# A change to a kernel

A Trainium2 kernel in raw Bass. Each change is traced through the code before it is run; then its result is given, and at the end why.

## The inputs

The reference program's inputs, by name, type and shape:

~~~text
x: float32 [4, 512, 128]
ctx_1024: float32 [4, 77, 128]
mask_Bx1xSx1_fk0: float32 [4, 1, 512, 1]
L0_attn_W_attn: float32 [128, 256]
L0_attn_W_k2: float32 [128, 128]
L0_attn_W_proj: float32 [128, 128]
L0_xattn_gamma_x: float32 [128]
L0_xattn_beta_x: float32 [128]
L0_xattn_gamma_l: float32 [128]
L0_xattn_beta_l: float32 [128]
L0_xattn_Wq: float32 [128, 512]
L0_xattn_Wkv: float32 [128, 1024]
L0_xattn_Wo: float32 [512, 128]
L0_ffn_sim_matrix: float32 [128, 16]
L0_ffn_gates: float32 [16]
L0_ffn_q_proj: float32 [16, 128, 64]
L0_ffn_k_proj: float32 [16, 128, 64]
L0_ffn_v_proj: float32 [16, 128, 64]
L0_ffn_o_proj: float32 [16, 64, 128]
L1_attn_WQ: float32 [128, 128]
L1_attn_WK: float32 [128, 128]
L1_attn_WV: float32 [128, 128]
L1_attn_WO: float32 [128, 128]
L1_xattn_wq_w: float32 [128, 128]
L1_xattn_wq_b: float32 [128]
L1_xattn_wk_w: float32 [128, 128]
L1_xattn_wk_b: float32 [128]
L1_xattn_wv_w: float32 [128, 128]
L1_xattn_wv_b: float32 [128]
L1_xattn_out_w: float32 [128, 128]
L1_xattn_out_b: float32 [128]
L1_ffn_Wg_s: float32 [256, 128]
L1_ffn_Wu_s: float32 [256, 128]
L1_ffn_Wd_s: float32 [128, 256]
L1_ffn_Wg: float32 [8, 256, 128]
L1_ffn_Wu: float32 [8, 256, 128]
L1_ffn_Wd: float32 [8, 128, 256]
L1_ffn_Wr: float32 [8, 128]
L1_ffn_rb: float32 [8]
L2_attn_W_value: float32 [128, 128]
L2_attn_b_value: float32 [128]
L2_attn_W_off: float32 [128, 128]
L2_attn_b_off: float32 [128]
L2_attn_W_attn: float32 [128, 64]
L2_attn_b_attn: float32 [64]
L2_attn_W_out: float32 [128, 128]
L2_attn_b_out: float32 [128]
L2_attn_W_proj: float32 [128, 128]
L2_attn_b_proj: float32 [128]
L2_xattn_wq: float32 [128, 128]
L2_xattn_bq: float32 [128]
L2_xattn_wk: float32 [128, 128]
L2_xattn_bk: float32 [128]
L2_xattn_wv: float32 [128, 128]
L2_xattn_bv: float32 [128]
L2_xattn_wo: float32 [128, 128]
L2_xattn_bo: float32 [128]
L2_ffn_w_q: float32 [2048, 128]
L2_ffn_keys: float32 [8, 32, 2, 128]
L2_ffn_expert_down: float32 [1024, 128]
L2_ffn_expert_up: float32 [1024, 128]
L2_ffn_norm_w: float32 [128]
L3_attn_Wq: float32 [128, 128]
L3_attn_bq: float32 [128]
L3_attn_Wk: float32 [128, 128]
L3_attn_bk: float32 [128]
L3_attn_Wv: float32 [128, 128]
L3_attn_bv: float32 [128]
L3_xattn_Wq: float32 [128, 1024]
L3_xattn_Wk: float32 [128, 1024]
L3_xattn_Wv: float32 [128, 1024]
L3_xattn_Wk_ip: float32 [128, 1024]
L3_xattn_Wv_ip: float32 [128, 1024]
L3_xattn_Wo: float32 [1024, 128]
L3_xattn_bo: float32 [128]
L3_ffn_w_gate: float32 [352, 128]
L3_ffn_w_up: float32 [352, 128]
L3_ffn_w_down: float32 [128, 352]
~~~

## The kernel

This version passes the check below. Parts that the changes do not touch are left out, as marked.

~~~python
from contextlib import ExitStack, contextmanager
from dataclasses import dataclass
from typing import Callable, Optional
import numpy as np
import concourse.bass as bass
from concourse import mybir
F32 = mybir.dt.float32
BF16 = mybir.dt.bfloat16
I32 = mybir.dt.int32
ALU = mybir.AluOpType
ACT = mybir.ActivationFunctionType
AX_X = mybir.AxisListType.X
P = 128
B, T, D = 4, 512, 128
TJ = T // P
LC = 77
# ... lines 17 to 25 left out
def host_constants():
# ... lines 27 to 41 left out
    selmax = np.zeros((P, HEADS8 // 2, P), np.float32)
# ... lines 43 to 127 left out
    I = 352
# ... lines 129 to 151 left out
def pack(tiles):
    rows = max(a.shape[0] for a in tiles.values())
    columns, places, at = [], {}, 0
# ... lines 155 to 158 left out
        places[name] = (at, a.shape)
        at += flat.shape[1]
    return np.concatenate(columns, axis=1), places
def views(tile, places):
    out = {}
    for name, (at, shape) in places.items():
# ... lines 165 to 171 left out
        self.sem, self.base = sem, base
# ... lines 173 to 192 left out
        self.bank = banks
# ... lines 194 to 197 left out
        for total in totals.values():
# ... lines 199 to 204 left out
        at, self.next_load = self.next_load, self.next_load + n
        return [Signal(sem, 0) for sem in self.load_sems[at:at + n]]
    def new_stage(self):
        self.at = self.arena_start
    def tile(self, name, shape, dt=F32):
        width = int(np.prod(shape[1:])) * (2 if dt == BF16 else 4)
        self.n_tiles += 1
        t = self.nc.alloc_sbuf_tensor_at(f"{name}_s{self.index}_{self.n_tiles}", shape, dt, offset=self.at)
        self.at += (width + 31) // 32 * 32
        assert self.at <= self.arena_end, (name, self.at - self.arena_end)
        return t
def half(h):
    return slice(64 * (h % 2), 64 * (h % 2) + 64)
# ... lines 218 to 227 left out
def weave(tracks):
    heads = []
# ... lines 230 to 237 left out
        after = next(steps, None)
# ... lines 239 to 260 left out
    bank = s.bank
# ... lines 262 to 277 left out
        pe.transpose(bank[1][:, 0:LC], s.ctx[0:LC, :], s.w["ident"][0:LC, 0:LC]).then_inc(turned.sem, 1)
        yield 6
        pe.wait_ge(*mask_loaded)
        pe.transpose(bank[2][:, 0:TJ], s.mask_rows[0:TJ, :], s.w["ident"][0:TJ, 0:TJ]).then_inc(turned.sem, 1)
# ... lines 282 to 291 left out
def add_norm(s, branch, branch_ready, out=None):
    chain, var_ready, eps_added, rstd_ready, x_ready, turned, xT_ready, stored = s.signals(
        chain=1 + TJ, var_ready=TJ, eps_added=1, rstd_ready=1, x_ready=TJ, turned=1 if out is None else 0, xT_ready=1 if out is None else 0, stored=16 if out is not None else 0)
    x = s.x
    res, stats, mv, ve, rstd = s.res, s.stats, s.mv, s.ve, s.rstd
    bank = s.bank
    s.x_ready, s.xT_ready = x_ready(TJ), xT_ready(1)
    def vector(v):
# ... lines 300 to 310 left out
        for j in range(TJ):
            v.tensor_scalar(x[:, j, :], res[:, j, :], mv[:, j, 0:1], rstd[:, j:j + 1],
                            ALU.subtract, ALU.mult).then_inc(x_ready.sem, 1)
    def gpsimd(g):
        yield 2
        g.wait_ge(*var_ready(TJ))
        g.tensor_scalar(ve[:], mv[:, :, 1], EPS, None, ALU.add).then_inc(eps_added.sem, 1)
# ... lines 318 to 338 left out
def attention8_plan(KC, T1, D1=0.7, D2=0.65):
    plan = []
    ring = []
# ... lines 342 to 350 left out
        at = T1 + D1 * n
# ... lines 352 to 357 left out
    T2 = end
# ... lines 359 to 365 left out
        at = T2 + D2 * (4 * u + 4) + 1.0
# ... lines 367 to 370 left out
    plan.sort(key=lambda step: step[0])
    return plan, ring, plan[-1][0]
def attention8(s, wq, wk, wv, scale, causal=False, bq=None, bk=None, bv=None, rope=False, wo=None, first_wait=None):
    H, G, KC = HEADS8, HEADS8 // 4, TJ
    T1 = 16.0 if rope else 10.0
    plan, ring, end = attention8_plan(KC, T1)
    slot = {step: n for n, step in enumerate(ring)}
    x, x_ready, xT_ready = s.x, s.x_ready, s.xT_ready
    (qk_projected, v_projected, qk_biased, rotated, rope_chain, roped, keys_split, queries_split, v_ready, ring_ready, stacks_copied,
     scores_read, chain, max_split, max_turned, max_copied, first_rows, last_rows, st_ready, exp_done, exp_masked, pv_done, out_copied, out_turned,
     att_ready, att_turned, attT_ready, branch_ready) = s.signals(
        qk_projected=2, v_projected=1 if wv is not None else 0, qk_biased=2, rotated=2 if rope else 0, rope_chain=4 if rope else 0,
        roped=2 if rope else 0, keys_split=4, queries_split=4, v_ready=1, ring_ready=len(ring) - 1, stacks_copied=H, scores_read=H * TJ,
        chain=12 + G, max_split=2, max_turned=2, max_copied=2, first_rows=16 * 6, last_rows=16 * 6, st_ready=H * KC, exp_done=H * KC,
# ... lines 385 to 391 left out
    s.at = under_PT
# ... lines 393 to 397 left out
    nm = s.tile("nm", [P, 2, TJ, 2, 3, H // 4])
    nmT = s.tile("nmT", [3 * H // 2, 2, T], BF16)
    rden = s.tile("rden", [P, TJ, 4])
    junk = rest
    attT, oT = qk[:, 0, :], qk[:, 1, :]
    bank, vaug = s.bank, s.vaug
# ... lines 404 to 409 left out
    def turn_bank(u):
        return bank[slot[("turn", 0)] % 4] if u == 0 else bank[3]
    def freed(n):
        kind, u = ring[n]
        if kind == "turn":
            return max_copied(u + 1)
        return stacks_copied(u + 1) if kind == "stack" else scores_read(u + 1)
    def tensor(pe):
# ... lines 418 to 440 left out
        for t, kind, u in plan:
            yield t
            if (kind, u) in slot:
                n = slot[(kind, u)]
                if n >= 4:
                    pe.wait_ge(*freed(n - 4))
# ... lines 447 to 463 left out
            elif kind == "st":
                g, c, i = ST[u]
                h = 4 * g + i
                if u == 0:
                    pe.wait_ge(*first_rows(96))
                    pe.wait_ge(*scores_read(H * TJ))
# ... lines 470 to 502 left out
    def sync(sp):
        for t, kind, u in plan:
            yield t
            if kind == "spread":
                sp.wait_ge(*max_copied(u + 1))
                for o in range(2):
                    for w in range(3):
                        row = 64 * o + 6 * HD8 + w
                        at = 12 * o + 4 * w
                        sp.dma_start(QS[row:row + 1, 4 * u:4 * u + 4, :], nmT[at:at + 4, u, :]).then_inc((first_rows, last_rows)[u].sem, 16)
    def scalar(a):
        for q, bias in ((1, bk), (0, bq)):
# ... lines 515 to 518 left out
            else:
                a.activation(qk[:, q, :], bank[q][:], ACT.Identity, bias=bias).then_inc(qk_biased.sem, 1)
# ... lines 521 to 525 left out
        for c in range(KC):
            from_ = bank[2][:, c * P:(c + 1) * P] if wv is not None else x[:, c, :]
            ins = a.copy(vaug[:, c, :, 0:HD8], from_.rearrange("p (h d) -> p h d", h=H))
        ins.then_inc(v_ready.sem, 1)
        for t, kind, u in plan:
            yield max(t, 3)
            if kind == "copy":
# ... lines 533 to 535 left out
                if q == 1:
                    a.activation(KS[:, i, :], bank[n % 4][:], ACT.Identity, bias=s.w["maxrows"][:, 0:1]).then_inc(stacks_copied.sem, 1)
                else:
                    a.copy(QS[:, i, :], bank[n % 4][:]).then_inc(stacks_copied.sem, 1)
            elif kind == "rows":
                a.wait_ge(*max_turned(u + 1))
                a.copy(nmT[:, u, :], turn_bank(u)[0:3 * H // 2, :]).then_inc(max_copied.sem, 1)
            elif kind == "exp":
# ... lines 544 to 547 left out
                a.activation(PT[:, u // 4 % 2, i, q0_of(c):T], bank[u % 3][:, q0_of(c):T], ACT.Exp, scale=scale).then_inc(exp_done.sem, 1)
# ... lines 549 to 555 left out
    def split_up(eng, q, done):
        whole, left, part = qk[:, q, :], rest[:, q, :], parts[:, q, :, :]
        eng.tensor_copy(part[:, 0, :], whole).then_inc(done.sem, 1)
        eng.wait_ge(*done(1))
        eng.tensor_tensor(left, whole, part[:, 0, :], ALU.subtract).then_inc(done.sem, 1)
        yield
        eng.wait_ge(*done(2))
        eng.tensor_copy(part[:, 1, :], left).then_inc(done.sem, 1)
        eng.wait_ge(*done(3))
        eng.tensor_tensor(part[:, 2, :], left, part[:, 1, :], ALU.subtract).then_inc(done.sem, 1)
# ... lines 566 to 579 left out
    def vector(v):
        if rope:
            link = Chain(v, rope_chain)
            for q in (1, 0):
# ... lines 584 to 587 left out
                v.tensor_tensor(qk[:, q, :], qk[:, q, :], rest[:, q, :], ALU.add).then_inc(roped.sem, 1)
# ... lines 589 to 592 left out
        link = Chain(v, chain)
        for t, kind, u in plan:
            yield t
            if kind == "max":
                h, j = scores[u]
                n = slot[("score", u)]
                v.wait_ge(*ring_ready(counted[("score", u)]))
                if causal:
                    w = (j + 1) * P
                    if u >= 2:
                        v.wait_ge(*scores_read(u - 1))
                    v.tensor_tensor_reduce(junk[:, u % 2, 0:w], bank[n % 4][:, 0:w], s.w["causal"][:, T - w:T], 1.0, -3e38,
                                           ALU.add, ALU.max, mx[:, j, h:h + 1]).then_inc(scores_read.sem, 1)
                else:
                    v.tensor_reduce(mx[:, j, h:h + 1], bank[n % 4][:], AX_X, ALU.max).then_inc(scores_read.sem, 1)
            elif kind == "split":
                by_parity = lambda t_: t_.rearrange("p j (g o) -> p j o g", o=2)
                v.wait_ge(*scores_read(H * TJ // 2 * (u + 1)))
                heads = slice(H // 2 * u, H // 2 * (u + 1))
                m, m16 = mx[:, :, heads], nm16[:, :, heads]
                link(v.tensor_scalar(m, m, -1.0, None, ALU.mult))
                for w in range(3):
                    link(v.tensor_copy(m16, m))
                    ins = v.tensor_copy(nm[:, u, :, :, w, :], by_parity(m16))
                    if w < 2:
                        link(v.tensor_tensor(m, m, m16, ALU.subtract))
                ins.then_inc(max_split.sem, 1)
            elif kind == "att":
# ... lines 621 to 625 left out
                v.tensor_tensor(s.att[:, :, 4 * u * HD8:(4 * u + 4) * HD8].rearrange("p j (h d) -> p j h d", h=4), t_[:, :, :, 0:HD8],
                                rden[:].unsqueeze(3).to_broadcast([P, TJ, 4, HD8]), ALU.mult).then_inc(att_ready.sem, 1)
# ... lines 628 to 630 left out
def project_out(s, attT, n_in, wo, ready, branch_ready, at, bo=None):
# ... lines 632 to 644 left out
def l0_attn(s):
    scale = HD8 ** -0.5
    xT_ready, rest_loaded = s.xT_ready, s.rest_loaded
    attention, att_ready = attention8(s, s.w["wqk0"][:, 0:D], s.w["wqk0"][:, D:2 * D], None, scale, causal=True)
    G = HEADS8 // 4
# ... lines 650 to 666 left out
    bank = s.bank
    SUMS = bank[2]
    groups = [(c, g) for g in range(G) for c in range(TJ)]
    D1 = 1.3
    T1 = 9.0
    plan = []
    for n, (c, g) in enumerate(groups):
        at = T1 + D1 * n
        plan += [(at, "weights", n), (at + 1.0, "mask", n), (at + 2.2, "sums", n)]
        if c == TJ - 1:
            plan += [(at + 2.6, "gather", g), (at + 3.0, "turn", g), (at + 3.4, "add", g)]
    plan.sort(key=lambda step: step[0])
    end = plan[-1][0]
    def tensor(pe):
# ... lines 681 to 697 left out
        for t, kind, u in plan:
# ... lines 699 to 717 left out
            elif kind == "turn":
                pe.wait_ge(*sums_copied(u + 1))
                for j in range(TJ):
                    mm = pe.transpose(SUMS[:, j * P:(j + 1) * P], sumsT[:, j * P:(j + 1) * P], s.w["ident"][:])
# ... lines 722 to 729 left out
        for j in range(TJ):
            mm = pe.transpose(bank[0][:, j * P:(j + 1) * P], s.att[:, j, :], s.w["ident"][:])
        mm.then_inc(att_turned.sem, 1)
        for t in project_out(s, attT, 1, s.w["wo0"][:].unsqueeze(1), attT_ready(1), branch_ready, end + 4)(pe):
            yield t
    def scalar(a):
        yield 2
        a.wait_ge(*projected(2))
        a.activation(kaT[:], bank[1][:], ACT.Tanh, scale=0.5 * 0.02 * scale).then_inc(tanh_done.sem, 1)
        a.wait_ge(*projected(3))
        a.activation(ka[:].rearrange("p j d -> p (j d)"), bank[2][:], ACT.Tanh, scale=0.5 * 0.02 * scale).then_inc(tanh_done.sem, 1)
        yield 4
        a.wait_ge(*qa_ready(1))
        for h in range(4):
            a.activation(qaH[:, h, :], qaT[:], ACT.Copy, scale=s.w["headcol4"][:, h:h + 1]).then_inc(heads_masked.sem, 1)
        for t, kind, u in plan:
            yield t
            if kind == "gather":
                a.wait_ge(*sums_ready(TJ * (u + 1)))
                a.copy(sumsT[:], SUMS).then_inc(sums_copied.sem, 1)
        yield end + 3
        a.wait_ge(*att_turned(1))
        a.copy(attT[:, 0, :], bank[0][:]).then_inc(attT_ready.sem, 1)
    def gpsimd(g):
        yield 4
        g.wait_ge(*tanh_done(2))
        g.tensor_scalar(ka[:], ka[:], 0.5, 0.5, ALU.mult, ALU.add).then_inc(ka_ready.sem, 1)
        for i in range(G):
            g.tensor_scalar(kaG[:, i, :], kaT[:], s.w["quadhalf"][:, i:i + 1], s.w["quadhalf"][:, i:i + 1], ALU.mult, ALU.add).then_inc(kaT_ready.sem, 1)
    def vector(v):
        yield 1
        v.wait_ge(*rest_loaded)
        v.wait_ge(*att_ready)
        v.tensor_tensor(err[:], s.x_next[:], s.att[:], ALU.subtract).then_inc(errors_ready.sem, 1)
        v.wait_ge(*projected(1))
        v.tensor_scalar(z[:], bank[0][:], scale, None, ALU.mult).then_inc(z_ready.sem, 1)
        yield 2
        v.wait_ge(*z_ready(1))
        v.scalar_tensor_tensor(qaT[:], z[:], 0.02, z[:], ALU.mult, ALU.min).then_inc(qa_ready.sem, 1)
        yield 7
        v.wait_ge(*states_ready(1))
        v.tensor_tensor(state[:], bank[3][:, 0:(TJ - 1) * P].rearrange("p (c d) -> p c d", d=D),
                        s.w["headblock"][:].unsqueeze(1).to_broadcast([P, TJ - 1, D]), ALU.mult).then_inc(states_masked.sem, 1)
        for t, kind, u in plan:
            yield max(t, 7)
            if kind == "mask":
                v.wait_ge(*w_ready(u + 1))
                if u >= 3:
                    v.wait_ge(*sums_ready(u - 2))
                v.tensor_tensor(W[:, u % 3], bank[u % 2].rearrange("p (h t) -> p h t", h=4),
                                s.w["strict_upper"][:].unsqueeze(1).to_broadcast([P, 4, P]), ALU.mult).then_inc(w_masked.sem, 1)
            elif kind == "add":
                v.wait_ge(*sums_turned(u + 1))
                heads = s.att[:, :, 4 * u * HD8:(4 * u + 4) * HD8].rearrange("p j (h d) -> p j h d", h=4)
                v.tensor_tensor(heads, heads, SUMS.rearrange("p (j h e) -> p j h e", j=TJ, h=4)[:, :, :, 0:HD8], ALU.add).then_inc(sums_added.sem, 1)
        yield end + 1
        v.wait_ge(*sums_added(G))
        v.wait_ge(*earlier_ready(1))
        v.tensor_tensor(s.att[:, 1:TJ, :], s.att[:, 1:TJ, :], bank[3][:, P:T].rearrange("p (j d) -> p j d", d=P), ALU.add).then_inc(error_added.sem, 1)
    errors = Program(end + 5, tensor=tensor, scalar=scalar, vector=vector, gpsimd=gpsimd)
    return [attention, errors], branch_psum(s), branch_ready(1)
SCALE64 = 64 ** -0.5
def attend64(s, H, qT, kT, tail_at, NK, values, chunks, wo, at, ready, bo=None):
# ... lines 793 to 813 stand in the diff
        if m % NC == NC - 1:
            plan += [(b + D2 + 1.0, "evac", m // NC)]
    plan.sort(key=lambda step: step[0])
# ... lines 817 to 824 stand in the diff
    gap = s.tile("gap", [P, S, TJ, H])
    lowest = s.tile("lowest", [P, TJ, H]) if has_main else low[:, 0]
# ... lines 827 to 839 stand in the diff
            if kind == "score":
# ... lines 841 to 851 stand in the diff
                        mm = pe.matmul(tail_scores(u)[:, jj, :], qT[half(h), h // 2, jj * P:(jj + 1) * P], kT[half(h), h // 2, tail_at:NK],
# ... lines 853 to 878 stand in the diff
                    mm = pe.matmul(bank[2 + i % 2][half(o), :], values[0:rows, c, 2 * i + o, :], PT[0:rows, u % 2, o, :],
                                   start=(c == 0), stop=(c == NC - 1), tile_position=(0, 64 * o), skip_group_check=True)
                mm.then_inc(value_done.sem, 1)
        for t in project_out(s, attT, PAIRS, wo, pair_copied(PAIRS), branch_ready, end + 1, bo=bo)(pe):
            yield t
    def scalar(a):
# ... lines 885 to 911 stand in the diff
                    a.wait_ge(*value_done(u - 1))
                for o in range(2):
                    a.wait_ge(*st_ready(2 * u + o + 1))
# ... lines 915 to 921 stand in the diff
        link(v.memset(nm[:], 0.0))
# ... lines 923 to 951 stand in the diff
                v.tensor_copy(attT[:, u, :], bank[2 + u % 2]).then_inc(pair_copied.sem, 1)
    return Program(end + 5, tensor=tensor, scalar=scalar, vector=vector), branch_ready(1)
def l0_xattn(s):
    H = 8
    NK = LC + T
    x_ready, xT_ready = s.x_ready, s.xT_ready
    s.new_stage()
    qT = s.tile("qT0x", [P, H // 2, T])
    kT = s.tile("kT0x", [P, H // 2, NK])
    values = s.tile("values0x", [P, 5, H, 64])
    kept = s.at
    normal = s.tile("normal0", [P, 5, D])
    lnT = s.tile("lnT", [P, T])
    xnT = s.tile("xnT", [P, LC])
    rotk = s.tile("rotk", [P, H // 2, LC])
    stats = s.tile("stats0", [P, 5, 6])
    mv = s.tile("mv0", [P, 5, 2])
    ve = s.tile("ve0", [P, 5])
    rstd = s.tile("rstd0", [P, 5])
    (stats_ready, var_ready, eps_added, rstd_ready, normed, turned, scaled, projected, copied_a, copied_v, rope_parts) = s.signals(
        stats_ready=6, var_ready=5, eps_added=1, rstd_ready=1, normed=5, turned=2, scaled=2, projected=15, copied_a=8, copied_v=7,
        rope_parts=2)
    bank = s.bank
    toks = [(s.x[:, j, :], P) for j in range(TJ)] + [(s.ctx[0:LC, :], LC)]
    units = ([("kx", 0)] + [("q", g) for g in range(4)] + [("rotate", 0)] + [("kl", g) for g in range(4)] + [("v", j) for j in range(5)])
    T1, D1 = 9.0, 1.0
    end = T1 + D1 * len(units) + 1.0
    def tail(b):
        return b[:, 0:4 * LC].rearrange("p (g n) -> p g n", g=4)
    def copy_out(copy, negate, u, sem):
        form, g = units[u]
        b = bank[u % 4]
        if form == "q":
            ins = negate(qT[:, g, :], b[:])
        elif form == "kl":
            ins = copy(kT[:, g, 0:T], b[:])
        elif form == "kx":
            ins = copy(kT[:, :, T:NK], tail(b))
        else:
            n = toks[g][1]
            ins = copy(values[0:n, g, :, :], b[0:n, :].rearrange("p (h d) -> p h d", d=64))
        ins.then_inc(sem, 1)
    def tensor(pe):
        yield 6
        pe.wait_ge(*xT_ready)
        for i, (t_, n) in enumerate(toks):
            pe.wait_ge(*normed(i + 1))
            o = bank[0][:, i * P:(i + 1) * P] if i < 4 else bank[1][:, 0:LC]
            mm = pe.transpose(o, normal[0:n, i, :], s.w["ident"][0:n, 0:n])
            if i >= 3:
                mm.then_inc(turned.sem, 1)
        yield T1
        pe.wait_ge(*scaled(2))
        for u, (form, g) in enumerate(units):
            yield T1 + D1 * u
            if u >= 4:
                pe.wait_ge(*(copied_a if u % 2 == 0 else copied_v)(u // 2 - 1))
            b = bank[u % 4]
            if form == "q":
                mm = pe.matmul(b[:], s.w["wq0x"][:, g * P:(g + 1) * P], lnT[:], start=True, stop=True)
            elif form == "kl":
                mm = pe.matmul(b[:], s.w["wkv0x"][:, g * P:(g + 1) * P], lnT[:], start=True, stop=True)
            elif form == "kx":
                for i in range(4):
                    mm = pe.matmul(tail(b)[:, i, :], s.w["wkv0x"][:, i * P:(i + 1) * P], xnT[:], start=True, stop=True)
            elif form == "rotate":
                pe.wait_ge(*copied_a(1))
                for i in range(4):
                    mm = pe.matmul(tail(b)[:, i, :], s.w["rot64"][:], kT[:, i, T:NK], start=True, stop=True)
            elif g < 4:
                mm = pe.matmul(b[:], lnT[:, g * P:(g + 1) * P], s.w["wkv0x"][:, 512:1024], start=True, stop=True)
            else:
                mm = pe.matmul(b[0:LC, :], xnT[:], s.w["wkv0x"][:, 512:1024], start=True, stop=True)
            mm.then_inc(projected.sem, 1)
    def scalar(a):
        yield 7
        a.wait_ge(*turned(1))
        a.activation(lnT[:], bank[0][:], ACT.Identity, bias=s.w["bl"][:, 0:1], scale=s.w["gl"][:, 0:1]).then_inc(scaled.sem, 1)
        a.wait_ge(*turned(2))
        a.activation(xnT[:], bank[1][:, 0:LC], ACT.Identity, bias=s.w["bx"][:, 0:1], scale=s.w["gx"][:, 0:1]).then_inc(scaled.sem, 1)
        for u in range(0, len(units), 2):
            yield T1 + D1 * u + 1.0
            a.wait_ge(*projected(u + 1))
            copy_out(a.copy, lambda to, of: a.activation(to, of, ACT.Copy, scale=-SCALE64), u, copied_a.sem)
    def gpsimd(g):
        yield 3
        g.wait_ge(*var_ready(5))
        g.tensor_scalar(ve[:], mv[:, :, 1], EPS, None, ALU.add).then_inc(eps_added.sem, 1)
        g.wait_ge(*eps_added(1))
        g.tensor_tensor(rstd[:], ve[:], s.minus_half[:, 0:5], ALU.pow).then_inc(rstd_ready.sem, 1)
    def vector(v):
# ... lines 1043 to 1045 left out
        for i, (t_, n) in enumerate(toks):
# ... lines 1047 to 1049 left out
        for i, (t_, n) in enumerate(toks):
# ... lines 1051 to 1053 left out
        for i, (t_, n) in enumerate(toks):
            v.tensor_scalar(normal[0:n, i, :], t_, mv[0:n, i, 0:1], rstd[0:n, i:i + 1],
                            ALU.subtract, ALU.mult).then_inc(normed.sem, 1)
        for u in range(1, len(units), 2):
            yield T1 + D1 * u + 1.0
            v.wait_ge(*projected(u + 1))
            if units[u][0] == "rotate":
                over4 = lambda t_: t_.unsqueeze(1).to_broadcast([P, 4, LC])
                v.tensor_tensor(rotk[:], tail(bank[u % 4]), over4(s.w["sin64"][:]), ALU.mult).then_inc(rope_parts.sem, 1)
                v.tensor_tensor(kT[:, :, T:NK], kT[:, :, T:NK], over4(s.w["cos64"][:]), ALU.mult).then_inc(rope_parts.sem, 1)
                v.wait_ge(*rope_parts(2))
                v.tensor_tensor(kT[:, :, T:NK], kT[:, :, T:NK], rotk[:], ALU.add).then_inc(copied_v.sem, 1)
# ... lines 1066 to 1068 left out
    s.at = kept
    attend, branch_ready = attend64(s, H, qT, kT, T, NK, values, [(c * P, P) for c in range(TJ)] + [(T, LC)], s.w["wo0x"], 0.0,
                                    [copied_a(8), copied_v(7)])
    return [project, attend], branch_psum(s), branch_ready
def l3_xattn(s):
    H = 16
# ... lines 1075 to 1077 left out
    qT = s.tile("qT3x", [P, H // 2, T])
    kT = s.tile("kT3x", [P, H // 2, LC])
    values = s.tile("values3x", [P, 1, H, 64])
    projected, copied_a, copied_v = s.signals(projected=12, copied_a=6, copied_v=6)
    bank = s.bank
    units = [("k", 0), ("k", 1)] + [("q", g) for g in range(8)] + [("v", g) for g in range(2)]
    D1 = 1.0
    end = D1 * len(units) + 1.5
    def keys(b):
        return b[:, 0:4 * LC].rearrange("p (g n) -> p g n", g=4)
    def copy_out(copy, negate, u, sem):
        form, g = units[u]
        b = bank[u % 4]
        if form == "q":
            ins = negate(qT[:, g, :], b[:])
        elif form == "k":
            ins = copy(kT[:, 4 * g:4 * g + 4, :], keys(b))
        else:
            ins = copy(values[0:LC, 0, 8 * g:8 * g + 8, :], b[0:LC, :].rearrange("p (h d) -> p h d", d=64))
        ins.then_inc(sem, 1)
    def tensor(pe):
# ... lines 1099 to 1101 left out
        for u, (form, g) in enumerate(units):
# ... lines 1103 to 1106 left out
            if form == "q":
                mm = pe.matmul(b[:], w["wq3x"][:, g * P:(g + 1) * P], s.xT[:], start=True, stop=True)
            elif form == "k":
                for i in range(4):
                    mm = pe.matmul(keys(b)[:, i, :], w["wk3x"][:, (4 * g + i) * P:(4 * g + i + 1) * P], s.ctxT[:], start=True, stop=True)
            else:
                mm = pe.matmul(b[0:LC, :], s.ctxT[:], w["wv3x"][:, g * 512:(g + 1) * 512], start=True, stop=True)
            mm.then_inc(projected.sem, 1)
    def scalar(a):
        for u in range(0, len(units), 2):
            yield D1 * u + 1.0
            a.wait_ge(*projected(u + 1))
            copy_out(a.copy, lambda to, of: a.activation(to, of, ACT.Copy, scale=-SCALE64), u, copied_a.sem)
    def vector(v):
        for u in range(1, len(units), 2):
# ... lines 1122 to 1125 left out
    attend, branch_ready = attend64(s, H, qT, kT, 0, LC, values, [(0, LC)], w["wo3x"], 0.0, [copied_a(6), copied_v(6)], bo=s.w["bo3x"][:])
    return [project, attend], branch_psum(s), branch_ready
def attention8_context(s, wq, wk, wv, scale, bq, bk, bv, wo, bo, query_mask=None):
    H, G, nk = HEADS8, HEADS8 // 4, LC
    x_ready, xT_ready, mask_ready = s.x_ready, s.xT_ready, s.mask_ready
    units = [(j, q) for j in range(TJ) for q in (0, 2, 1, 3)]
    D1, D2 = 0.6, 1.7
    T1 = 6.0
    plan = []
    for n in range(len(units)):
        plan += [(T1 + D1 * n, "score", n), (T1 + D1 * n + 1.0, "max", n)]
    Tm = T1 + D1 * len(units) + 1.0
    plan += [(Tm, "split", 0), (Tm + 1.5, "turn", 0), (Tm + 2.2, "rows", 0)]
    T2 = Tm + 3.0
    for m in range(H // 2):
        b = T2 + D2 * m
# ... lines 1142 to 1144 left out
    plan.sort(key=lambda step: step[0])
    end = plan[-1][0]
    (projected, q_ready, keys_ready, v_ready, scores_ready, scores_read, chain, max_split, max_turned, max_copied, st_ready, exp_done, pv_done,
     out_copied, out_turned, att_ready, att_turned, attT_ready, branch_ready) = s.signals(
        projected=3, q_ready=1 + 4, keys_ready=1, v_ready=1, scores_ready=len(units), scores_read=len(units),
        chain=7 + G * (2 if query_mask is not None else 1), max_split=1, max_turned=1, max_copied=1, st_ready=H, exp_done=H, pv_done=G,
# ... lines 1151 to 1156 left out
    part = s.tile("part8", [P, TJ, H], BF16)
    nm = s.tile("nm8", [P, TJ, 4, 32])
    nmT = s.tile("nmT8", [P, T], BF16)
# ... lines 1160 to 1163 left out
    bank = s.bank
    def score_bank(u):
        return bank[u % 4][:, 0:4 * nk]
# ... lines 1167 to 1170 left out
    def tensor(pe):
# ... lines 1172 to 1181 left out
        for t, kind, u in plan:
            yield t
            if kind == "score":
                j, q = units[u]
                if u >= 4:
                    pe.wait_ge(*scores_read(u // 2 * 2 - 2))
                pe.matmul(score_bank(u), qG[half(q // 2), q, j * P:(j + 1) * P], keys[half(q // 2)].rearrange("p h n -> p (h n)"),
                          start=True, stop=True, tile_position=(64 * (q // 2), 0)).then_inc(scores_ready.sem, 1)
            elif kind == "turn":
                pe.wait_ge(*max_split(1))
                for j in range(TJ):
                    mm = pe.transpose(bank[3][:, j * P:(j + 1) * P], nm[:, j].rearrange("p q r -> p (q r)"), s.w["ident"][:])
# ... lines 1194 to 1226 left out
    def scalar(a):
# ... lines 1228 to 1230 left out
        for q in range(4):
            a.activation(qG[:, q, :], bank[0][:], ACT.Identity, bias=bqG[:, q:q + 1], scale=s.w["quadcol"][:, q:q + 1]).then_inc(q_ready.sem, 1)
        for t, kind, u in plan:
            yield t
            if kind == "rows":
                a.wait_ge(*max_turned(1))
                a.copy(nmT[:], bank[3]).then_inc(max_copied.sem, 1)
            elif kind == "exp":
                if u >= 4:
                    a.wait_ge(*pv_done(u // 2 - 1))
                for o in range(2):
                    n = 2 * u + o
                    a.wait_ge(*st_ready(n + 1))
                    a.activation(PT[0:nk, n // 4 % 2, n % 4, :], bank[o][0:nk, :], ACT.Exp, scale=scale).then_inc(exp_done.sem, 1)
# ... lines 1245 to 1252 left out
    def vector(v):
        link = Chain(v, chain)
        places = nm[:, :, :, 0:12].rearrange("p j q (g w) -> p j q g w", w=3)
# ... lines 1256 to 1260 left out
        v.scalar_tensor_tensor(keys[:], bank[1][:, 0:nk].unsqueeze(1).to_broadcast([P, 4, nk]), bk,
                               s.w["headcol4"][:].unsqueeze(2).to_broadcast([P, 4, nk]), ALU.add, ALU.mult).then_inc(keys_ready.sem, 1)
# ... lines 1263 to 1267 left out
        for t, kind, u in plan:
            yield t
            if kind == "max":
                j, q = units[u]
                v.wait_ge(*scores_ready(u + 1))
                v.tensor_reduce(mx[:, j, 4 * q:4 * q + 4], score_bank(u).rearrange("p (h n) -> p h n", h=4), AX_X, ALU.max).then_inc(scores_read.sem, 1)
            elif kind == "split":
                v.wait_ge(*scores_read(len(units)))
                link(v.tensor_scalar(mx[:], mx[:], -1.0, None, ALU.mult))
                for w in range(3):
                    link(v.tensor_copy(part[:], mx[:]))
                    ins = v.tensor_copy(places[:, :, :, :, w], part[:].rearrange("p j (q g) -> p j q g", q=4))
                    if w < 2:
                        link(v.tensor_tensor(mx[:], mx[:], part[:], ALU.subtract))
                ins.then_inc(max_split.sem, 1)
            elif kind == "att":
# ... lines 1284 to 1291 left out
                v.tensor_tensor(s.att[:].rearrange("p j (q g d) -> p j q g d", q=4, g=G)[:, :, :, u, :], t_[:, :, :, 0:HD8],
                                rden[:].unsqueeze(3).to_broadcast([P, TJ, 4, HD8]), ALU.mult).then_inc(att_ready.sem, 1)
# ... lines 1294 to 1308 left out
def l0_ffn(s):
    E = 16
    x, x_ready, xT_ready, loaded = s.x, s.x_ready, s.xT_ready, s.moe_loaded
    w = s.moe
    bank = s.bank
# ... lines 1314 to 1317 left out
    qT = s.tile("qT0f", [64, T])
    kT = s.tile("kT0f", [64, T])
# ... lines 1320 to 1331 left out
    total = s.tile("total", [P, TJ])
# ... lines 1333 to 1337 left out
    units = [(j, g) for j in range(TJ) for g in range(E // 2)]
    U = len(units)
    chain, logits_ready, norm_ready, inv_ready, gated_ready, exp_ready, projected, mixed, mixed_all, turned, qk_ready, v_ready = s.signals(
        chain=2 + 2 + TJ + 2 + 2 + 2 + 1 + 4, logits_ready=1, norm_ready=1, inv_ready=1, gated_ready=1, exp_ready=1, projected=U, mixed=2 * U,
        mixed_all=1, turned=1, qk_ready=1, v_ready=1)
    T1, D1 = 12.0, 0.75
# ... lines 1344 to 1367 left out
    def mix_scalar(a):
        yield 9
        a.wait_ge(*gated_ready(1))
        a.activation(gated[:], gated[:], ACT.Exp).then_inc(exp_ready.sem, 1)
# ... lines 1372 to 1374 left out
        a.copy(kT[:], bank[1][0:64, :]).then_inc(qk_ready.sem, 1)
    def mix_vector(v):
        link = Chain(v, chain)
# ... lines 1378 to 1402 left out
        v.tensor_tensor(gated[:], gated[:], over_experts(peak[:]), ALU.subtract).then_inc(gated_ready.sem, 1)
# ... lines 1404 to 1409 left out
        for n, (j, g) in enumerate(units):
            yield T1 + D1 * n
            v.wait_ge(*projected(n + 1))
            for i in range(2):
# ... lines 1414 to 1417 left out
                else:
                    v.wait_ge(*mixed(2 * n + i - 1))
                    v.scalar_tensor_tensor(mix[:, i, j, :], src, rw[:, j, e:e + 1], mix[:, i, j, :],
                                           ALU.mult, ALU.add).then_inc(mixed.sem, 1)
        yield end1 - 4
        v.wait_ge(*mixed(2 * U))
        v.tensor_tensor(mix[:, 0], mix[:, 0], mix[:, 1], ALU.add).then_inc(mixed_all.sem, 1)
# ... lines 1425 to 1430 left out
    scale = 64 ** -0.5
# ... lines 1432 to 1500 left out
    s.at = kept
# ... lines 1502 to 1566 left out
def l1_ffn(s):
    E = EXPERTS
    xT_ready = s.xT_ready
    expert_loaded = s.expert_loaded
    bank = s.bank
    units = [(e, i) for e in range(E) for i in range(2)]
    logits_ready, tanh_ready, logits_read, chain, up_ready, act_ready, gate_read, hidden_ready, down_ready, added = s.signals(
# ... lines 1574 to 1583 left out
    D1 = 2.8
# ... lines 1585 to 1639 left out
    def vector(v):
        link = Chain(v, chain)
# ... lines 1642 to 1650 left out
        def add(e):
# ... lines 1652 to 1718 left out
    rows = s.tile("rows", [P, TJ, 16 * R])
# ... lines 1720 to 1724 left out
    bank = s.bank
# ... lines 1726 to 1728 left out
    D1 = 5.0
# ... lines 1730 to 1808 left out
        link = Chain(v, chain)
# ... lines 1810 to 1839 left out
def l2_ffn(s):
    NH, NK, EC = 8, 32, 8
# ... lines 1842 to 1844 left out
    bank = s.bank
    N = TJ * NH
    (chain, limits_ready, squares_ready, eps_added, inv_ready, xs_ready, xs_turned, xnT_ready, hidden_ready, gelu_ready, sim_ready, sim_copied, summed,
     risen, marked, added, weighted, out_ready) = s.signals(
        chain=1 + 4 * TJ, limits_ready=TJ, squares_ready=1, eps_added=1, inv_ready=1, xs_ready=TJ, xs_turned=1, xnT_ready=1, hidden_ready=EC, gelu_ready=EC,
# ... lines 1850 to 1866 left out
    T1, D1 = 24.0, 3.2
# ... lines 1868 to 1938 left out
    def scalar(a):
# ... lines 1940 to 1956 left out
        for j in range(TJ):
            for h in range(NH):
                n = j * NH + h
                yield at(j, h) + 0.4
                total, ready = sum_of(n)
# ... lines 1962 to 1970 left out
    def vector(v):
        link = Chain(v, chain)
# ... lines 1973 to 1980 left out
        def best_keys(j):
            v.wait_ge(*sim_copied(j + 1))
            for h in range(NH):
                for q in range(2):
                    ins = v.max(top[:, h, q, :], sim[:, j % 2, h, q, :])
            link(ins)
        def thresholds(j):
# ... lines 1988 to 1991 left out
            for h in range(NH):
                ins = v.max(best[:, h, :], cand[:, h].rearrange("p a b -> p (a b)"))
# ... lines 1994 to 1996 left out
        def floored(j, h):
            n = j * NH + h
            total, ready = sum_of(n)
# ... lines 2000 to 2027 left out
    rows, n = src.shape
    blocks = lambda t_: t_.rearrange("p (b q) -> p b q", q=16)
    spread = lambda t_: t_.unsqueeze(2).to_broadcast([rows, n // 16, 16])
    link(v.tensor_reduce(block_max, blocks(src), AX_X, ALU.max, apply_absolute_value=True))
# ... lines 2032 to 2044 left out
QUANTISE_LINKS = 10
# ... lines 2046 to 2048 left out
def l3_ffn(s):
    I = 352
# ... lines 2051 to 2053 left out
    bank = s.bank
    chain, xq_turned, xqT_ready, up_ready, tanh_ready, gate_read, h_read, hq_turned, hqT_ready, branch_ready = s.signals(
        chain=4 * QUANTISE_LINKS, xq_turned=2, xqT_ready=2, up_ready=TJ, tanh_ready=TJ, gate_read=TJ, h_read=TJ, hq_turned=2, hqT_ready=6,
# ... lines 2057 to 2122 left out
        link = Chain(v, chain)
# ... lines 2124 to 2151 left out
def program(nc, t, places):
    k = Shared()
    with ExitStack() as ctx:
# ... lines 2155 to 2158 left out
        psum = ctx.enter_context(nc.psum_tensor("psum", [P, 8, 512], F32))
        k.bank = [psum[:, i, :] for i in range(8)]
# ... lines 2161 to 2181 left out
        for i in range(STREAMS):
            sems = [ctx.enter_context(nc.semaphore(f"signal{i}_{n}")) for n in range(SIGNALS)]
# ... lines 2184 to 2258 left out
def setup(nc, k, t, loads, places, late_loads, late_loaded, streams, sems):
    I = 352
# ... lines 2261 to 2273 left out
    raw_loaded, loaded, ready, squared, summed, floored, inverted, sig, weff_ready, chain, quantised, turned, copied = sems
# ... lines 2275 to 2323 left out
            def link(ins):
                ins.then_inc(chain, 1)
                count[0] += 1
                v.wait_ge(chain, count[0])
# ... lines 2328 to 2351 left out
def kernel(**inputs):
# ... lines 2353 to 2355 left out
    arrays, tensors, places = {}, {"constants": {}}, {}
# ... lines 2357 to 2362 left out
        packed, places[group] = pack(tiles)
# ... lines 2364 to 2367 left out
    tensors["out"] = nc.dram_tensor("out_x", (B, T, D), F32, kind="ExternalOutput").ap()
# ... lines 2369 to 2371 left out
~~~

## The check

Each version is built for the chip and then run in the instruction-level simulator with its race detector on. The run must end, and the outputs must be finite and agree with the reference within bounds. A version can fail by a data race, a semaphore race, a deadlock, NaN or inf, wrong values, a read of memory that it has not written, or a refusal by the build. The simulator fills memory that was never written with NaN and refuses most reads of bytes that still belong to an earlier tile.

## Change 1, to the kernel above

~~~diff
--- before.py
+++ after.py
@@ -793,21 +793,28 @@
     PAIRS, NC = H // 2, len(chunks)
     has_main = tail_at > 0
     S = 2 if has_main else 1
-    ring = []
+    units = []
     for i in range(PAIRS):
         if has_main:
-            ring += [("main", 2 * i + o, j) for j in range(TJ) for o in range(2)]
-        ring += [("tail", 2 * i + o, 0) for o in range(2)]
+            units += [("main", 2 * i + o, j) for j in range(TJ) for o in range(2)]
+        units += [("tail", 2 * i + o, 0) for o in range(2)]
+    U = len(units)
+    turn_slot = min(U // 2 + 8, U)
+    slot = [u + (u >= turn_slot) for u in range(U)]
     D1, D2 = 0.8, 2.1
     plan = []
-    for n in range(len(ring)):
-        plan += [(at + D1 * (n // 2 * 2), "score", n), (at + D1 * n + 1.0, "max", n), (at + D1 * n + 1.8, "den", n)]
-    Tm = at + D1 * len(ring) + 2.0
-    if has_main:
-        plan += [(Tm, "gap", 0), (Tm + 0.6, "factor", 0), (Tm + 1.2, "total", 0)]
-        Tm += 1.8
-    plan += [(Tm, "log", 0), (Tm + 0.8, "split", 0), (Tm + 2.3, "turn", 0), (Tm + 3.0, "rows", 0)]
-    T2 = Tm + 3.8
+    for u in range(U):
+        t = at + D1 * slot[u]
+        plan += [(t - D1 * (u % 2), "score", u), (t + 1.0, "max", u), (t + 1.8, "den", u)]
+    for k, t in enumerate((at + D1 * (U // 2) + 2.0, at + D1 * (U + 1) + 2.0)):
+        if has_main:
+            plan += [(t, "gap", k), (t + 0.6, "factor", k), (t + 1.2, "total", k)]
+            t += 1.8
+        plan += [(t, "log", k), (t + 0.8, "split", k)]
+        if k == 0:
+            t = max(at + D1 * turn_slot, t + 2.3) - 2.3
+        plan += [(t + 2.3, "turn", k), (t + 3.0, "rows", k)]
+    T2 = max(at + D1 * (U + 1) + 2.0, plan[-9 if has_main else -5][0] + 0.8)
     for m in range(PAIRS * NC):
         b = T2 + D2 * m
         plan += [(b, "st", m), (b + 1.0, "exp", m), (b + D2 + 0.1, "value", m)]
@@ -817,8 +824,8 @@
     end = plan[-1][0]
     (scores_ready, lows_ready, scores_read, chain, gap_ready, factor_ready, total_ready, log_ready, rows_split, rows_turned, rows_copied, st_ready,
      exp_done, value_done, pair_copied, branch_ready) = s.signals(
-        scores_ready=len(ring), lows_ready=len(ring), scores_read=len(ring), chain=7 + (2 if has_main else 0), gap_ready=1 if has_main else 0,
-        factor_ready=1 if has_main else 0, total_ready=1 if has_main else 0, log_ready=1, rows_split=1, rows_turned=1, rows_copied=1,
+        scores_ready=U, lows_ready=U, scores_read=U, chain=13 + (4 if has_main else 0), gap_ready=2 if has_main else 0,
+        factor_ready=2 if has_main else 0, total_ready=2 if has_main else 0, log_ready=2, rows_split=2, rows_turned=2, rows_copied=2,
         st_ready=PAIRS * NC * 2, exp_done=PAIRS * NC * 2, value_done=PAIRS * NC, pair_copied=PAIRS, branch_ready=1)
     low = s.tile("low", [P, S, TJ, H])
     den = s.tile("den", [P, S, TJ, H])
@@ -827,13 +834,23 @@
     total = s.tile("total64", [P, TJ, H]) if has_main else den[:, 0]
     log = s.tile("log", [P, TJ, H])
     part = s.tile("part", [P, TJ, H], BF16)
-    nm = s.tile("nm", [P, TJ, 2, 64])
-    nmT = s.tile("nmT", [P, T], BF16)
+    nm = s.tile("nm", [P, 2, TJ, 2, 64])
+    nmT = s.tile("nmT", [P, 2, T], BF16)
     PT = s.tile("PT", [P, 2, 2, T])
     attT = qT
     bank = s.bank
-    def tail_scores(n):
-        return bank[n % 4][:, 0:TJ * LC].rearrange("p (j n) -> p j n", j=TJ)
+    def score_bank(u):
+        return bank[slot[u] % 4]
+    def tail_scores(u):
+        return score_bank(u)[:, 0:TJ * LC].rearrange("p (j n) -> p j n", j=TJ)
+    def turn_bank(k):
+        return bank[turn_slot % 4] if k == 0 and turn_slot < U else bank[3]
+    def freed(n):
+        if n == turn_slot:
+            return rows_copied(1)
+        return scores_read(n - (n > turn_slot) + 1)
+    def heads(k):
+        return slice(PAIRS * k, PAIRS * (k + 1))
     def tensor(pe):
         for t, kind, u in plan:
             yield t
@@ -841,11 +858,12 @@
                 if u == 0:
                     for r in ready:
                         pe.wait_ge(*r)
-                if u >= 4 and u % 2 == 0:
-                    pe.wait_ge(*scores_read(u - 2))
-                form, h, j = ring[u]
+                if slot[u] >= 4 and u % 2 == 0:
+                    pe.wait_ge(*freed(slot[u] - 4))
+                    pe.wait_ge(*freed(slot[u + 1] - 4))
+                form, h, j = units[u]
                 if form == "main":
-                    mm = pe.matmul(bank[u % 4][:], qT[half(h), h // 2, j * P:(j + 1) * P], kT[half(h), h // 2, 0:tail_at],
+                    mm = pe.matmul(score_bank(u)[:], qT[half(h), h // 2, j * P:(j + 1) * P], kT[half(h), h // 2, 0:tail_at],
                                    start=True, stop=True, tile_position=(64 * (h % 2), 0))
                 else:
                     for jj in range(TJ):
@@ -853,26 +871,38 @@
                                        start=True, stop=True, tile_position=(64 * (h % 2), 0))
                 mm.then_inc(scores_ready.sem, 1)
             elif kind == "turn":
-                pe.wait_ge(*rows_split(1))
+                pe.wait_ge(*rows_split(u + 1))
+                if u == 0:
+                    pe.wait_ge(*freed(turn_slot - 4))
+                    if turn_slot == U:
+                        pe.wait_ge(*scores_read(U))
+                else:
+                    pe.wait_ge(*rows_copied(1))
                 for j in range(TJ):
-                    mm = pe.transpose(bank[3][:, j * P:(j + 1) * P], nm[:, j].rearrange("p o r -> p (o r)"), s.w["ident"][:])
+                    mm = pe.transpose(turn_bank(u)[:, j * P:(j + 1) * P], nm[:, u, j].rearrange("p o r -> p (o r)"), s.w["ident"][:])
                 mm.then_inc(rows_turned.sem, 1)
             elif kind == "st":
                 i, c = u // NC, u % NC
                 k0, rows = chunks[c]
+                k, g = i // (PAIRS // 2), i % (PAIRS // 2)
                 if u == 0:
                     pe.wait_ge(*rows_copied(1))
+                    pe.wait_ge(*scores_read(U))
                 else:
                     pe.wait_ge(*exp_done(2 * u))
+                if u == PAIRS * NC // 2:
+                    pe.wait_ge(*rows_copied(2))
                 for o in range(2):
                     pe.matmul(bank[o][0:rows, :], kT[half(o), i, k0:k0 + rows], qT[half(o), i, :], start=True, stop=False, tile_position=(64 * o, 0))
                 for o in range(2):
-                    pe.matmul(bank[o][0:rows, :], s.w["selmax"][64 * o:64 * o + 3 * PAIRS, i, 0:rows], nmT[64 * o:64 * o + 3 * PAIRS, :],
+                    pe.matmul(bank[o][0:rows, :], s.w["selmax"][64 * o:64 * o + 3 * PAIRS // 2, g, 0:rows], nmT[64 * o:64 * o + 3 * PAIRS // 2, k, :],
                               start=False, stop=True, tile_position=(64 * o, 0)).then_inc(st_ready.sem, 1)
             elif kind == "value":
                 i, c = u // NC, u % NC
                 rows = chunks[c][1]
                 pe.wait_ge(*exp_done(2 * u + 2))
+                if u == 1:
+                    pe.wait_ge(*rows_copied(2))
                 if c == 0 and i >= 2:
                     pe.wait_ge(*pair_copied(i - 1))
                 for o in range(2):
@@ -885,27 +915,27 @@
         for t, kind, u in plan:
             yield t
             if kind == "den":
-                form, h, j = ring[u]
+                form, h, j = units[u]
                 a.wait_ge(*lows_ready(u + 1))
                 if u >= 4:
                     a.wait_ge(*scores_read(u - 3))
                 junk = PT[:, u // 2 % 2, u % 2, :]
                 if form == "main":
-                    ins = a.activation(junk, bank[u % 4][:], ACT.Exp, bias=low[:, 1, j, h:h + 1], scale=-1.0, accum_out=den[:, 1, j, h:h + 1])
+                    ins = a.activation(junk, score_bank(u)[:], ACT.Exp, bias=low[:, 1, j, h:h + 1], scale=-1.0, accum_out=den[:, 1, j, h:h + 1])
                 else:
                     for jj in range(TJ):
                         ins = a.activation(junk[:, jj * LC:(jj + 1) * LC], tail_scores(u)[:, jj, :], ACT.Exp, bias=low[:, 0, jj, h:h + 1],
                                            scale=-1.0, accum_out=den[:, 0, jj, h:h + 1])
                 ins.then_inc(scores_read.sem, 1)
             elif kind == "factor":
-                a.wait_ge(*gap_ready(1))
-                a.activation(gap[:], gap[:], ACT.Exp).then_inc(factor_ready.sem, 1)
+                a.wait_ge(*gap_ready(u + 1))
+                a.activation(gap[:, :, :, heads(u)], gap[:, :, :, heads(u)], ACT.Exp).then_inc(factor_ready.sem, 1)
             elif kind == "log":
-                a.wait_ge(*(total_ready(1) if has_main else scores_read(len(ring))))
-                a.activation(log[:], total[:], ACT.Ln).then_inc(log_ready.sem, 1)
+                a.wait_ge(*(total_ready(u + 1) if has_main else scores_read(U // 2 * (u + 1))))
+                a.activation(log[:, :, heads(u)], total[:, :, heads(u)], ACT.Ln).then_inc(log_ready.sem, 1)
             elif kind == "rows":
-                a.wait_ge(*rows_turned(1))
-                a.copy(nmT[:], bank[3]).then_inc(rows_copied.sem, 1)
+                a.wait_ge(*rows_turned(u + 1))
+                a.copy(nmT[:, u, :], turn_bank(u)).then_inc(rows_copied.sem, 1)
             elif kind == "exp":
                 rows = chunks[u % NC][1]
                 if u >= 2:
@@ -915,7 +945,7 @@
                     a.activation(PT[0:rows, u % 2, o, :], bank[o][0:rows, :], ACT.Exp, scale=-1.0).then_inc(exp_done.sem, 1)
     def vector(v):
         link = Chain(v, chain)
-        places = nm[:, :, :, 0:3 * PAIRS].rearrange("p j o (g w) -> p j o g w", w=3)
+        places = [nm[:, k, :, :, 0:3 * PAIRS // 2].rearrange("p j o (g w) -> p j o g w", w=3) for k in range(2)]
         yield at
         for r in ready:
             v.wait_ge(*r)
@@ -923,29 +953,33 @@
         for t, kind, u in plan:
             yield t
             if kind == "max":
-                form, h, j = ring[u]
+                form, h, j = units[u]
                 v.wait_ge(*scores_ready(u + 1))
                 if form == "main":
-                    v.tensor_reduce(low[:, 1, j, h:h + 1], bank[u % 4][:], AX_X, ALU.min).then_inc(lows_ready.sem, 1)
+                    v.tensor_reduce(low[:, 1, j, h:h + 1], score_bank(u)[:], AX_X, ALU.min).then_inc(lows_ready.sem, 1)
                 else:
                     v.tensor_reduce(low[:, 0, :, h], tail_scores(u), AX_X, ALU.min).then_inc(lows_ready.sem, 1)
             elif kind == "gap":
-                v.wait_ge(*lows_ready(len(ring)))
-                link(v.tensor_tensor(lowest[:], low[:, 0], low[:, 1], ALU.min))
-                v.tensor_tensor(gap[:], lowest[:].unsqueeze(1).to_broadcast([P, S, TJ, H]), low[:], ALU.subtract).then_inc(gap_ready.sem, 1)
+                hs = heads(u)
+                v.wait_ge(*lows_ready(U // 2 * (u + 1)))
+                link(v.tensor_tensor(lowest[:, :, hs], low[:, 0, :, hs], low[:, 1, :, hs], ALU.min))
+                v.tensor_tensor(gap[:, :, :, hs], lowest[:, :, hs].unsqueeze(1).to_broadcast([P, S, TJ, PAIRS]), low[:, :, :, hs],
+                                ALU.subtract).then_inc(gap_ready.sem, 1)
             elif kind == "total":
-                v.wait_ge(*scores_read(len(ring)))
-                v.wait_ge(*factor_ready(1))
-                link(v.tensor_tensor(gap[:], gap[:], den[:], ALU.mult))
-                v.tensor_tensor(total[:], gap[:, 0], gap[:, 1], ALU.add).then_inc(total_ready.sem, 1)
+                hs = heads(u)
+                v.wait_ge(*scores_read(U // 2 * (u + 1)))
+                v.wait_ge(*factor_ready(u + 1))
+                link(v.tensor_tensor(gap[:, :, :, hs], gap[:, :, :, hs], den[:, :, :, hs], ALU.mult))
+                v.tensor_tensor(total[:, :, hs], gap[:, 0, :, hs], gap[:, 1, :, hs], ALU.add).then_inc(total_ready.sem, 1)
             elif kind == "split":
-                v.wait_ge(*log_ready(1))
-                link(v.tensor_tensor(log[:], log[:], lowest[:], ALU.subtract))
+                v.wait_ge(*log_ready(u + 1))
+                l, p_ = log[:, :, heads(u)], part[:, :, heads(u)]
+                link(v.tensor_tensor(l, l, lowest[:, :, heads(u)], ALU.subtract))
                 for w in range(3):
-                    link(v.tensor_copy(part[:], log[:]))
-                    ins = v.tensor_copy(places[:, :, :, :, w], part[:].rearrange("p j (g o) -> p j o g", o=2))
+                    link(v.tensor_copy(p_, l))
+                    ins = v.tensor_copy(places[u][:, :, :, :, w], p_.rearrange("p j (g o) -> p j o g", o=2))
                     if w < 2:
-                        link(v.tensor_tensor(log[:], log[:], part[:], ALU.subtract))
+                        link(v.tensor_tensor(l, l, p_, ALU.subtract))
                 ins.then_inc(rows_split.sem, 1)
             elif kind == "evac":
                 v.wait_ge(*value_done(NC * (u + 1)))
~~~

### Trace

**Step 1. The diff in order, no judgement.**
- Plan hunk: `ring` becomes `units`, with `U`, `turn_slot` and `slot[u]`. The log, split, turn and rows steps now occur for k = 0 and 1, and `T2` is recomputed.
- Signals hunk: `chain=13 + (4 if has_main else 0)`. Gap, factor, total, log, split, turned and copied counts become 2.
- Tiles hunk: `nm` [P,2,TJ,2,64] and `nmT` [P,2,T]. New helpers are `score_bank`, `turn_bank`, `freed` and `heads`.
- Tensor hunks: the score waits go through `freed`. `turn` has per-k waits, `st` uses halves `k, g`, and `value` gets a wait at u == 1.
- Scalar hunks: `den` reads `score_bank`, while `factor`, `log` and `rows` work per half.
- Vector hunks: `places` becomes a list, and gap, total and split work per half.

**Step 2. Geometry of the two callers.** `l0_xattn`: H = 8, PAIRS = 4, NC = 5, has_main, U = 4·(8+2) = 40, `turn_slot` = min(28, 40) = 28. Slots 0..27 are units 0..27, and unit 28 sits in slot 29. `l3_xattn`: H = 16, PAIRS = 8, NC = 1, `tail_at` = 0, U = 16, `turn_slot` = min(16, 16) = 16, slot[u] = u. Both pass `at` = 0.0.

**Step 3. Are the halves the right heads?** For l0, the first 20 units are pairs 0 and 1, so heads 0..3, and `heads(0)` is 0:4. For l3, units 0..7 are heads 0..7, and `heads(0)` is 0:8. `U // 2 * (u + 1)` gives 20/40 and 8/16, so every value read by a half is counted.

**Step 4. Bank ring in l0.** Unit 24 is in slot 24, bank 0. The turn takes bank 28 % 4 = 0 and waits `freed(24)` = scores_read(25), which covers unit 24. Unit 28 (slot 29, bank 1) waits scores_read(26). Unit 29 (slot 30, bank 2) waits scores_read(27). Unit 31 (slot 32, bank 0) waits `freed(28)` = rows_copied(1), and unit 30 has scores_read(28). Unit 32 (slot 33) waits `freed(29)` = scores_read(29), which covers unit 28. Last, unit 39 (slot 40, bank 0) waits `freed(36)` = scores_read(36), covering unit 35 in slot 36. Each reuse is held back by its bank's last reader.

**Step 5. Plan times in l0.** k = 0: gap 18.0, factor 18.6, total 19.2, log 19.8, split 20.6; t becomes max(22.4, 22.1) − 2.3 = 20.1, turn 22.4, rows 23.1. On PE, units 26 and 27 are at 20.8, turn at 22.4, and units 28 and 29 at 23.2. On ScalarE, den 24 is at 21.0, before rows 0 at 23.1, so the turn's scores_read(25) can be met. Unit 31 scores at 24.8, after rows 0. No cycle here.

k = 1: gap 34.8, log 36.6, split 37.4, turn 38.9, rows 39.6. `T2` = max(34.8, plan[-9] + 0.8). Entry −9 is turn 0 and not rows 0, but 23.2 is below 34.8 either way. st 0 is at 34.8, exp 0 at 35.8, value 0 at 37.0, st 1 at 36.9, exp 1 at 37.9, value 1 at 39.1, exp 2 at 40.0. Value 1 waits rows_copied(2); ScalarE does rows 1 at 39.6, after exp 1, and needs turn 1 at 38.9, which precedes value 1 on PE. That chain runs forward.

**Step 6. Does exp overwrite den's junk in `PT` unordered?** st 0 waits scores_read(U) and exp waits st_ready, so all den writes have completed.

**Step 7. Plan times in l3.** For k = 0, t = 0.8·8 + 2 = 8.4: log 8.4, split 9.2. Then `t = max(at + D1 * turn_slot, t + 2.3) - 2.3` = max(12.8, 10.7) − 2.3 = 10.5. So turn 0 is at 12.8 and rows 0 at 13.5. Den steps are at 0.8·u + 1.8: den 13 at 12.2, den 14 at 13.0, den 15 at 13.8. The last scores, units 14 and 15, are at 11.2.

**Step 8. Who must go first on ScalarE?** The sorted plan gives ScalarE: den 14 (13.0), rows 0 (13.5), den 15 (13.8). Turn 0 on PE has `if turn_slot == U: pe.wait_ge(*scores_read(U))`, so it needs 16 den completions. The sixteenth increment is `ins.then_inc(scores_read.sem, 1)` of den 15. Rows 0 first does `a.wait_ge(*rows_turned(u + 1))` = rows_turned(1), raised only by turn 0's last transpose. So rows 0 waits for turn 0, turn 0 waits for den 15, and den 15 stands behind rows 0 on ScalarE's own stream. The Trainium skill's PSUM page says ScalarE's queue is strict FIFO, and each engine has one instruction stream.

**Step 9. Can something else break the cycle?** Log 0 needs scores_read(8) and split 0 follows, so the turn's first wait passes. `freed(12)` = scores_read(13) passes too. With 15 den done, scores_read stops at 15. `weave` interleaves tracks, with lines left out, but all these steps belong to the same `scalar` generator, whose yields come in plan order. A constant offset changes nothing: 13.5 against 13.8 is a gap of 0.3. A different track cannot raise scores_read.

**Step 10. Remaining places.** Chain: memset 1, split 1 + 3 + 2 = 6 per half gives 13; gap and total add 2 per half, 17 with main. The counts match. `places[k]` has PAIRS/2 groups by 3 parts by 2 parities, and `p_` has PAIRS heads, so shapes agree. `nmT` rows 64·o .. 64·o + 3·PAIRS/2 match `selmax` index g. `nm` is zeroed whole by the memset. Growth is 2048 + 1024 = 3072 bytes; the arena total cannot be formed from the printed lines.

**Step 11. Weighing.** The l0 stage holds its order. In l3 the ScalarE order rows 0 before den 15, against the turn's wait for all 16 reads, forms a cycle on every schedule. No earlier certain fault appears. The forecast is a deadlock in the l3 cross attention, found when the run stops or earlier.

Verdict before the run: it deadlocks (chance of passing: 3 in 100).

### Result

The version failed with a data race.

~~~text
PsumBankConflict: PSUM bank conflict (core 0): PE WRITE(psum) and the earlier DVE READ(psum) both use PSUM bank 1, partitions 0-31, and nothing orders them: the earlier instruction is DVE instruction #422 and engine PE is only synchronized with DVE instructions through #421.
Prior Instruction I-22867 : DVE TensorReduce wait:S[signal0_32]>=13 out=[dt.float32@low_s0_42_238_set+1:[[64, 128], [8, 4]]] in=[dt.float32@psum_set+512:[[4096, 128], [77, 4], [1, 77]]] op=AluOpType.min axis=AxisListType.X  update:S[signal0_33]++1
Current Instruction I-2196 :  PE Matmult out=[dt.float32@psum_set+512:[[4096, 128], [1, 512]]] in=[dt.float32@kT0x_s0_32_228_set+151373:[[2356, 64], [1, 512]], dt.float32@qT0x_s0_31_227_set+131712:[[2048, 64], [1, 128]]] start_tensor_calc=True stop_tensor_calc=True tile_size=(64, 128) tile_position=(64, 0)  update:S[signal0_32]++1
~~~

## Trying a fix

The PE write is l0's main score of head 3, j 1: unit 13, bank 1, issued without the wait that belongs to unit 12. The DVE read is the tail of head 1, unit 9, also bank 1. `plan` computes unit 13's time as 0.8·13 − 0.8, which rounds to 9.6, while 0.8·12 rounds to 9.600000000000001. The sort therefore puts score 13 before score 12 and its `freed(9)`, scores_read(10). The line with `t - D1 * (u % 2)` set this off. Both units need one identical time, computed from the even unit's slot, so the stable sort keeps them in order. The cycle of steps 8 and 9 in l3 remains: turn 0 needs den 15, which follows rows 0. Slot 16's bank, 0, needs only scores_read(13); using it removes the wait on den 15.

~~~diff
--- before.py
+++ after.py
@@ -806,5 +806,5 @@
     for u in range(U):
         t = at + D1 * slot[u]
-        plan += [(t - D1 * (u % 2), "score", u), (t + 1.0, "max", u), (t + 1.8, "den", u)]
+        plan += [(at + D1 * slot[u // 2 * 2], "score", u), (t + 1.0, "max", u), (t + 1.8, "den", u)]
     for k, t in enumerate((at + D1 * (U // 2) + 2.0, at + D1 * (U + 1) + 2.0)):
         if has_main:
@@ -845,5 +845,5 @@
         return score_bank(u)[:, 0:TJ * LC].rearrange("p (j n) -> p j n", j=TJ)
     def turn_bank(k):
-        return bank[turn_slot % 4] if k == 0 and turn_slot < U else bank[3]
+        return bank[turn_slot % 4] if k == 0 else bank[3]
     def freed(n):
         if n == turn_slot:
@@ -875,6 +875,4 @@
                 if u == 0:
                     pe.wait_ge(*freed(turn_slot - 4))
-                    if turn_slot == U:
-                        pe.wait_ge(*scores_read(U))
                 else:
                     pe.wait_ge(*rows_copied(1))
~~~

Equal times keep each even score and its two waits ahead of the odd score, in every pair. In l3, turn 0 writes bank 0 after unit 12's readers, and st 0 waits rows_copied(1) before reusing it. Turn 1 keeps bank 3, and rows_split(2) implies all reads. No count or tile changes, and the build already reached simulation. The main risk is another fault in later code that the early race hid. Chance of passing: 88 in 100.

The patched version passed the check.

The passing run confirms that the race is gone; the patched version was not run on a chip. The `score` hunk cures the fault by putting the waits back in front of both matmuls of a pair, and gives up no part of the change. The two `turn` hunks rest on the code: no run showed the l3 cycle or tested them alone. One wait is wider than needed: in l0, value 1 still writes bank 2, yet waits rows_copied(2).

## Why change 1 failed

Steps with equal keys keep their append order under Python's stable sort; keys that are equal only on paper need not. A wait placed on the even step covers the odd one only while that order holds. Before the change, `at + D1 * (n // 2 * 2)` gave both steps of a pair the same number, so the even unit's wait always stood before both matmuls.

The deciding rule is the message's bank conflict. The Trainium skill's PSUM page agrees: a TensorE write and a VectorE read that overlap in one bank and quadrant raise `PSUM_COLLISION`, and colliding readers mostly get wrong data. A chip is exposed too.

The trace in hindsight. The forecast was wrong. Step 4 concluded "Each reuse is held back by its bank's last reader". It credited the even unit's waits to the odd unit, assuming that the even one is issued first, and it tried only units from 24 upward. Steps 5 and 7 treated pair times as equal decimals ("units 26 and 27 are at 20.8"). Evaluating `t - D1 * (u % 2)` in floating point for every pair would have shown the inversion, and the replaced line in the diff had used one product for both.

Step 11's "The l0 stage holds its order" and "No earlier certain fault appears" are false.

The cycle of steps 7 to 9 stands on the code, but no run showed it: the race stopped the failing version first. The patched version keeps rows 0 ahead of den 15, but its turn 0 no longer waits for that den, so the passing run says nothing against those steps.

To carry over. When a change computes sort keys for steps that used to tie, and a wait sits on only one of them, evaluate both keys in floating point. Where the pair can invert, the other step runs without the wait.
